# A change to a kernel

A Trainium2 kernel in raw Bass. Each change is traced through the code before it is run; then its result is given, and at the end why.

## The inputs

From the reference program:

~~~python
kernel_name = 'mk_sandwich_d1_jaxref_r8_afa092'
_drawn_inputs = setup_inputs
def setup_inputs(seed: int=0):
    np.random.seed(seed)
    _w = jnp.asarray
    def _L0_attn_setup():
        import jax, jax.numpy as jnp
        import numpy as np
        B, S, E, H = (4, 512, 128, 16)
        D = E // H
        def _phi(x):
            return jax.nn.elu(x) + 1.0
        key = jax.random.key(seed)
        k1, k2, k3 = jax.random.split(key, 3)
        x = jax.random.normal(k1, (B, S, E), dtype=jnp.float32)
        W_qkv = jax.random.normal(k2, (E, 3 * E), dtype=jnp.float32) * E ** (-0.5)
        b_qkv = jnp.zeros((3 * E,), dtype=jnp.float32)
        W_proj = jax.random.normal(k3, (E, E), dtype=jnp.float32) * E ** (-0.5)
        b_proj = jnp.zeros((E,), dtype=jnp.float32)
        return {'x': x, 'W_qkv': W_qkv, 'b_qkv': b_qkv, 'W_proj': W_proj, 'b_proj': b_proj}
    _L0_attn_in = _L0_attn_setup()
    def _L0_ffn_setup():
        import jax, jax.numpy as jnp
        import numpy as np
        EPS = 1e-05
        LN_EPS = 1e-05
        NUM_EXPERTS = 8
        TOP_K = 2
        HIDDEN = 128
        INTER = 256
        def _swiglu(x, wg, wu, wd):
            return jax.nn.silu(x @ wg) * (x @ wu) @ wd
        key = jax.random.key(seed)
        ks = jax.random.split(key, 10)
        B, S, H, I, E = (8, 512, HIDDEN, INTER, NUM_EXPERTS)
        std_h = 1.0 / np.sqrt(H)
        std_i = 1.0 / np.sqrt(I)
        return {'x': jax.random.normal(ks[0], (B, S, H), dtype=jnp.float32), 'ln_scale': jnp.ones((H,), dtype=jnp.float32), 'ln_bias': jnp.zeros((H,), dtype=jnp.float32), 'gate_w': jax.random.normal(ks[1], (E, H), dtype=jnp.float32) * 0.01, 'Wg': jax.random.normal(ks[2], (E, H, I), dtype=jnp.float32) * std_h, 'Wu': jax.random.normal(ks[3], (E, H, I), dtype=jnp.float32) * std_h, 'Wd': jax.random.normal(ks[4], (E, I, H), dtype=jnp.float32) * std_i, 'sWg': jax.random.normal(ks[5], (H, I), dtype=jnp.float32) * std_h, 'sWu': jax.random.normal(ks[6], (H, I), dtype=jnp.float32) * std_h, 'sWd': jax.random.normal(ks[7], (I, H), dtype=jnp.float32) * std_i}
    _L0_ffn_in = _L0_ffn_setup()
    _d = {'L0_attn_x': _L0_attn_in['x'], 'L0_attn_W_qkv': _L0_attn_in['W_qkv'], 'L0_attn_b_qkv': _L0_attn_in['b_qkv'], 'L0_attn_W_proj': _L0_attn_in['W_proj'], 'L0_attn_b_proj': _L0_attn_in['b_proj'], 'L0_ffn_ln_scale': _L0_ffn_in['ln_scale'], 'L0_ffn_ln_bias': _L0_ffn_in['ln_bias'], 'L0_ffn_gate_w': _L0_ffn_in['gate_w'], 'L0_ffn_Wg': _L0_ffn_in['Wg'], 'L0_ffn_Wu': _L0_ffn_in['Wu'], 'L0_ffn_Wd': _L0_ffn_in['Wd'], 'L0_ffn_sWg': _L0_ffn_in['sWg'], 'L0_ffn_sWu': _L0_ffn_in['sWu'], 'L0_ffn_sWd': _L0_ffn_in['sWd']}
    _x0 = _d['L0_attn_x']
    _d['L0_attn_x'] = jax.random.normal(jax.random.fold_in(jax.random.key(seed), 1), (8, 1024, 128), dtype=_x0.dtype)
    del _x0
    return _d
def setup_inputs(seed=0):
    import zlib
    import numpy as np
    out = dict(_drawn_inputs(seed))
    spreads = {'L0_attn_b_qkv': (0.0, 0.1),
     'L0_attn_b_proj': (0.0, 0.1),
     'L0_ffn_ln_scale': (1.0, 0.2),
     'L0_ffn_ln_bias': (0.0, 0.1)}
    factors = {}
    for name, (base, spread) in spreads.items():
        noise = np.random.default_rng([zlib.crc32(name.encode()), seed]).standard_normal(out[name].shape)
        drawn = base * np.exp(spread * noise) if base else spread * noise
        out[name] = jnp.asarray(drawn.astype(out[name].dtype))
    for name, factor in factors.items():
        out[name] = (out[name] * factor).astype(out[name].dtype)
    return out
~~~

## The kernel

This version passes the check below. Parts that the changes do not touch are left out, as marked.

~~~python
import concourse.bass as bass
from concourse import mybir
from contextlib import ExitStack
P = 128
E = 128
B, S = 8, 1024
NT = S // P
HEADS, D = 16, 8
INTER = 256
IC = INTER // P
NE = 8
TOK = B * S
W = 2 * P
CAP = TOK + W
ROW = E + 16
UNITS = 2 * TOK // W + NE
SLOTS = NE * CAP + NE * W
# ... lines 18 to 29 stand in the diff
LN_EPS = 1e-5
EPS = 1e-5
SHIFT = 17
X_STATS_AT = (16, 18, 19, 21, 22, 24, 25, 27)
# ... lines 34 to 51 left out
KEEP = 2 * NT * E + NT
def program(nc, x, w_qkv, b_qkv, w_proj, b_proj, ln_scale, ln_bias, gate_w, wg, wu, wd, swg, swu, swd, out):
    f32, f32r, bf16, i32 = mybir.dt.float32, mybir.dt.float32r, mybir.dt.bfloat16, mybir.dt.int32
    ALU, ACT, AX = mybir.AluOpType, mybir.ActivationFunctionType, mybir.AxisListType
    ds = bass.ds
# ... lines 57 to 59 left out
    slots_dram = nc.dram_tensor("slots_dram", (SLOTS, ROW), f32, kind="Internal").ap()
# ... lines 61 to 63 left out
    with ctx:
        def sb(name, shape, dt=f32):
            return ctx.enter_context(nc.sbuf_tensor(name, shape, dt))
        def pb(name):
            return ctx.enter_context(nc.psum_tensor(name, [P, 512], f32))
        def sem(name):
            return ctx.enter_context(nc.semaphore(name))
# ... lines 71 to 99 left out
        keep = sb("keep", [P, B, KEEP])
# ... lines 101 to 106 left out
        q_e = sb("q_e", [P, 2, 512])
# ... lines 108 to 120 left out
        sum_r, gap_r, mean_r, var_r = (sb(f"{i}_r", [P, 2 * NT]) for i in ("sum", "gap", "mean", "var"))
        ve_a, nt_a, r_a = (sb(f"{i}_a", [P, NT]) for i in ("ve", "nt", "r"))
# ... lines 123 to 125 left out
        ve = sb("ve", [P, 2 * NT])
# ... lines 127 to 142 left out
        esum = sb("esum", [P, NT])
        den = sb("den", [P, NT])
        wden = sb("wden", [P, NT])
        pos = sb("pos", [P, NT, NE])
        slot_f = sb("slot_f", [P, 2 * NT])
# ... lines 148 to 157 stand in the diff
        cnt = sb("cnt", [P, NE])
        tl_i = sb("tl_i", [P, NE], i32)
        tl_s = sb("tl_s", [P, NE], i32)
        tl = sb("tl", [P, NE])
# ... lines 162 to 164 left out
        past = sb("past", [P, UNITS, NE])
        pk_sum = sb("pk_sum", [P, UNITS])
        pk_i = sb("pk_i", [P, UNITS], i32)
        unit_row = sb("unit_row", [P, UNITS], i32)
        unit_e = sb("unit_e", [P, 2 + UNITS])
        unit_ei = sb("unit_ei", [P, UNITS], i32)
        own_terms = sb("own_terms", [P, GROUPS, QU])
        own_f = sb("own_f", [P, GROUPS])
        own_i = sb("own_i", [P, GROUPS], i32)
        before_i = sb("before_i", [P, GROUPS], i32)
        unit_pack = sb("unit_pack", [P, GROUPS], i32)
        unit_ef = sb("unit_ef", [P, UNITS])
        unit_w = sb("unit_w", [P, UNITS], i32)
        pad_f = sb("pad_f", [P, NE])
# ... lines 179 to 185 stand in the diff
        bank_g = [pb("bank_g0"), pb("bank_g1")]
        bank_h = [pb("bank_h0"), pb("bank_h1")]
        ring = [bank_g[0], bank_h[0], bank_g[1], bank_h[1]]
        w_loaded, sw_loaded, ew_loaded = sem("w_loaded"), sem("sw_loaded"), sem("ew_loaded")
# ... lines 190 to 199 left out
        gate_ps, up_ps, y_ps, xbT_ps = sem("gate_ps"), sem("up_ps"), sem("y_ps"), sem("xbT_ps")
        cnt_ps = sem("cnt_ps")
        sgate_ps, sup_ps, sy_ps = sem("sgate_ps"), sem("sup_ps"), sem("sy_ps")
        xnT_sb, q_exp, kv_exp, uT_sb, r_done = sem("xnT_sb"), sem("q_exp"), sem("kv_exp"), sem("uT_sb"), sem("r_done")
        xbT_hi = sem("xbT_hi")
# ... lines 205 to 211 stand in the diff
        dve = sem("dve")
        sp_passed = sem("sp_passed")
        dve_passed, pool_passed = sem("dve_passed"), sem("pool_passed")
        att_sb, pq_sb, pk_sb, kvm_sb = sem("att_sb"), sem("pq_sb"), sem("pk_sb"), sem("kvm_sb")
        x1_done = sem("x1_done")
        r_ready, oh_ready, slots_ready, rc_ready = sem("r_ready"), sem("oh_ready"), sem("slots_ready"), sem("rc_ready")
        hid_sb, xbT_lo, yi_sb = sem("hid_sb"), sem("xbT_lo"), sem("yi_sb")
        w_split = sem("w_split")
        shid_sb = sem("shid_sb")
        pads_ready, table_ready = sem("pads_ready"), sem("table_ready")
# ... lines 222 to 228 stand in the diff
        pair_sum, pair_read = sem("pair_sum"), sem("pair_read")
        def of(b, n, k=0):
            return b * n + k
        def is_int(b):
            return isinstance(b, int)
        def w_unit(i):
            return wgu[0][:, i % WSLOTS * 2:i % WSLOTS * 2 + 2, :]
        def pair(b):
            places = [wgu[1][:, i * NE // 2:(i + 1) * NE // 2, :].bitcast(f32).rearrange("p e n -> p (e n)") for i in range(2)]
            places += [hid_s[:, :, :, :].rearrange("p a c n -> p (a c n)"), pad_rows[:, :, :].rearrange("p e n -> p (e n)")[:, 0:2 * NT * E]]
            return places[b % SLOTS_C].rearrange("p (t c n) -> p t c n", c=2, n=E)
        def late(b):
            return is_int(b) and b >= B - LATE
        def uT_at(b):
            return xnT if is_int(b) and b == B - 1 else uT
        def kept(b, a, z):
            return keep[:, ds(b, 1), a:z].rearrange("p b n -> p (b n)")
        def schedule(step):
            for s in range(B + 2):
                step(s, s % 2)
        def has(b):
            return not is_int(b) or 0 <= b < B
        block = ctx.enter_context(nc.Block())
        @block.sync
        def _(sp):
            def load_x(b):
                if b >= 2:
                    sp.wait_ge(x_loaded[b % 2], 16 * (b // 2))
                sp.dma_start(kept(b, 0, NT * E), x_v[b, :, :]).then_inc(x_loaded[b % 2], 16)
# ... lines 258 to 265 left out
            sp.dma_start(swgu[:, 0:INTER], swg).then_inc(sw_loaded, 16)
            sp.dma_start(swgu[:, INTER:2 * INTER], swu).then_inc(sw_loaded, 16)
            sp.dma_start(swdn[:, :].rearrange("p (c n) -> p c n", c=IC), swd.rearrange("(c p) n -> p c n", p=P)).then_inc(sw_loaded, 16)
            for h in range(2):
                e = slice(h * NE // 2, (h + 1) * NE // 2)
                stage = gu_stage[:, h, :].rearrange("p (e n) -> p e n", e=NE // 2)
                sp.dma_start(stage[:, :, 0:INTER], wg[e, :, :].rearrange("e p n -> p e n")).then_inc(ew_loaded, 16)
                sp.dma_start(stage[:, :, INTER:2 * INTER], wu[e, :, :].rearrange("e p n -> p e n")).then_inc(ew_loaded, 16)
# ... lines 274 to 276 left out
            sp.dma_start(slots_dram[NE * CAP:SLOTS, :].rearrange("(p e) n -> p (e n)", p=P),
                         spare_rows.rearrange("p e n -> p (e n)")).then_inc(spare_in, 16)
            for b in range(2, B):
                if b == 4:
                    sp.wait_ge(spare_in, 16)
                if b == B - 2:
# ... lines 283 to 287 left out
            for e in range(NE):
                row = sp.value_load(pad_i[0:1, e:e + 1], min_val=0, max_val=NE * CAP - W)
                sp.dma_start(slots_dram[ds(row, W), :].rearrange("(p t) n -> p (t n)", t=TILES),
                             pad_rows[:, TILES * e:TILES * e + TILES, :].rearrange("p t n -> p (t n)")).then_inc(pads_in, 16)
            def load_weights(n, i):
                e = sp.value_load(unit_ei[0:1, ds(n, 1)], min_val=0, max_val=NE - 1)
                sp.dma_start(w_unit(i).bitcast(f32).rearrange("p a n -> p (a n)"),
                             wgu_dram[ds(e, 1), :, :, :].rearrange("e p a n -> p (e a n)")).then_inc(w_in[i % WSLOTS], 16)
# ... lines 296 to 302 stand in the diff
                load_weights(i, i)
            sp.wait_ge(pads_in, 16 * NE)
            for lane in lane_out:
                sp.wait_ge(lane, 16 * (2 * NT // LANES) * B)
            for i in range(QU):
                load_unit(i, i)
            with sp.Fori(0, GROUPS - 1) as j:
                for i in range(QU):
                    sp.wait_ge(up_ps, of(j, QU, i + 1))
                    sp.sem_inc(sp_passed, 1)
                    load_weights(j * QU + i + WSLOTS, i)
                    if i % HALF == 0:
                        sp.wait_ge(yi_sb, of(j, 2, i // HALF + 1))
                        sp.sem_inc(sp_passed, 1)
                    load_unit(j * QU + i + QU, i)
            for i in range(QU - WSLOTS):
                sp.wait_ge(up_ps, UNITS - QU + i + 1)
                load_weights(UNITS - QU + i + WSLOTS, i)
            def load_pair(b):
                if b >= SLOTS_C:
# ... lines 323 to 332 stand in the diff
            for b in range(SLOTS_C + 2):
                load_pair(b)
            for b in range(B):
                store(b)
                if b + SLOTS_C + 2 < B:
                    load_pair(b + SLOTS_C + 2)
            sp.wait_ge(stored, 16 * B)
        @block.gpsimd
        def _(pool):
# ... lines 342 to 378 left out
            pool.sem_inc(spares, 1)
# ... lines 380 to 384 left out
            for stage, (hi, lo) in halves:
                g.tensor_tensor(lo, stage, hi.bitcast(f32), ALU.subtract).then_inc(w_split, 1)
            def scatter(k, par):
                pool.wait_ge(slots_ready, k + 1)
                for i in range(2 * NT):
                    t, c = divmod(i, 2)
                    if i % LANES == 0:
                        if k < B - 1 and (k or i):
                            for lane in lane_out:
                                pool.wait_ge(lane, 16 * (k * (2 * NT // LANES) + i // LANES))
                        pool.sem_inc(pool_passed, 1)
                    g.indirect_dma_start(slots_dram, bass.IndirectOffsetOnAxis(ap=slot_i[par][:, c * NT + t:c * NT + t + 1], axis=0),
                                         u_row[par][:, t, :], None).then_inc(lane_out[i % LANES], 16)
            for k in range(B):
                scatter(k, k % 2)
            def scatter_y(n_, i, half):
                h, k = i // HALF, i % HALF
                if k == 0:
                    pool.wait_ge(yi_sb, half)
                for t in range(TILES):
                    pool.wait_ge(y_sb, TILES * n_ + t + 1)
                    pool.sem_inc(pool_passed, 1)
                    at = TILES * k + t
                    g.indirect_dma_start(routed_dram, bass.IndirectOffsetOnAxis(ap=yi[:, h, at:at + 1], axis=0), yb[h][:, at, :], None).then_inc(y_out[h], 16)
# ... lines 409 to 427 stand in the diff
            pe.wait_ge(consts, 1)
            pe.wait_ge(setup_ps, 1)
            mm(bank_h[0][:, 0:NE], ones[:, :], gate_s[:, :], start=True, stop=True)
            mm(bank_h[0][:, NE:2 * NE], ln_bi_w[:, :], gate_t[:, :], start=True, stop=True).then_inc(setup_ps, 1)
            def attn(k, uses):
                pe.wait_ge(kvm_sb, of(k, 1, 1))
                pe.wait_ge(pq_sb, of(k, 2, 2))
                for i in uses:
# ... lines 436 to 439 left out
                    for h in range(2):
                        t = 2 * i + h
                        last = mm(bank_p[i % 2][:, 256 * h:256 * h + E + HEADS], pqT[:, t * P:(t + 1) * P], kvm[:, :], start=True, stop=True)
                    last.then_inc(attn_ps, 1)
            def transpose_xn(f):
                pe.wait_ge(xn_act, of(f, 1, 1))
                for i in range(2):
# ... lines 447 to 456 left out
                    for t in range(4 * i, 4 * i + 4):
                        last = nc.tensor.transpose(bank_t[i][:, (t % 4) * P:(t % 4 + 1) * P], xn[:, t, :], ident[:, :])
                    last.then_inc(xnT_ps, 1)
            def queries(f):
                for i in range(2):
# ... lines 462 to 465 left out
                    mm(bank_p[i][:, :], wqkv[:, 0:E], xnT[:, i * 512:(i + 1) * 512], start=False, stop=True).then_inc(q_ps, 1)
            def keys_values(f):
                for i in range(4):
# ... lines 469 to 472 left out
                    for h in range(2):
# ... lines 474 to 476 left out
                        last = mm(o, xnT[:, t * P:(t + 1) * P], wqkv[:, E:3 * E], start=False, stop=True)
                    last.then_inc(kv_ps, 1)
                for t in range(NT):
                    if t % 2 == 0:
                        pe.wait_ge(pk_sb, of(f, 4, t // 2 + 1))
                    last = mm(bank_t[0][:, 0:E + 1], pk[:, t, :], v1[:, t, :], start=t == 0, stop=t == NT - 1)
                last.then_inc(sum_ps, 1)
            def shared(m, par, stage):
# ... lines 485 to 487 left out
                first = is_int(m) and m == 0 and half == 0
                def gate_up(c, which):
                    bank = ring[(k + 2 * c + which) % 4]
                    last = mm(bank[:, :], swgu[:, which * INTER + c * P:which * INTER + (c + 1) * P], uT_at(m)[:, half * 512:(half + 1) * 512], start=True, stop=True)
                    last.then_inc(sup_ps if which else sgate_ps, 1)
# ... lines 493 to 506 left out
                if stage in (4, 6):
                    pe.wait_ge(shid_sb, of(m, 4, 2 * half + 2))
                    for t in range(4):
                        for c in range(IC):
                            last = mm(ring[k % 4][:, t * P:(t + 1) * P], hid_s[:, half, c, t * P:(t + 1) * P], swdn[:, c * E:(c + 1) * E], start=c == 0, stop=c == IC - 1)
                    last.then_inc(sy_ps, 1)
            def transpose_u(k, par, uses):
                for i in uses:
# ... lines 515 to 517 left out
                    for t in range(4 * i, 4 * i + 4):
                        last = nc.tensor.transpose(bank_t[1 - i][:, (t % 4) * P:(t % 4 + 1) * P], u_row[par][:, t, 0:E], ident[:, :])
                    last.then_inc(uT_ps, 1)
            def logits(k):
                for t in range(NT):
                    if t % 4 == 0:
                        pe.wait_ge(uT_sb, of(k, 2, t // 4 + 1))
                    last = mm(bank_t[1][:, t * NE:(t + 1) * NE], uT_at(k)[:, t * P:(t + 1) * P], gate_c[:, :], start=True, stop=True)
                last.then_inc(logit_ps, 1)
            def ranks(m):
# ... lines 528 to 533 left out
                mm(o[:, 64:128], ones_bf[:, 0:P], total_bf[:, :].unsqueeze(1).to_broadcast([P, NT, NE]), start=False, stop=True).then_inc(rank_ps, 1)
# ... lines 535 to 559 left out
            def late_stages(a, z):
                for i in range(a, z):
                    shared(B - LATE + i // STAGES, (B - LATE + i // STAGES) % 2, i % STAGES)
                    if i == COUNT_AT:
                        pe.wait_ge(oh_ready, B + 1)
                        mm(bank_t[0][:, 0:NE], ones_bf[:, 0:P], total_bf[:, :], start=True, stop=True).then_inc(cnt_ps, 1)
# ... lines 566 to 572 left out
            pe.wait_ge(sy_sb, 2 * B)
# ... lines 574 to 576 left out
            def load_pack(j):
                pe.reg_load(pack_reg, unit_pack[0:1, ds(j, 1)])
            def group_experts():
                at = {i: 3 * (i if i >= 0 else QU + 2 + i) for i in range(-2, QU)}
                number = pe.snap(pack_reg, min_val=0, max_val=(1 << 3 * (QU + 2)) - 1)
# ... lines 582 to 589 stand in the diff
            def gate_up(j, n_, i):
                pe.wait_ge(w_in[i % WSLOTS], j * (16 * QU // WSLOTS) + 16 * (i // WSLOTS) + 16)
                pe.wait_ge(xbT_lo, n_ + 1)
# ... lines 593 to 599 stand in the diff
                pe.wait_ge(hid_sb, n_ + 1)
                if not first:
# ... lines 602 to 628 stand in the diff
            A = nc.scalar.activation
            def xnT_of(f):
                for i in range(2):
                    act.wait_ge(xnT_ps, of(f, 2, i + 1))
                    A(xnT[:, i * 512:(i + 1) * 512], bank_t[i][:, :], ACT.Copy).then_inc(xnT_sb, 1)
            def exps(f):
                for i in range(2):
                    act.wait_ge(q_ps, of(f, 2, i + 1))
                    A(q_e[:, i, :], bank_p[i][:, :], ACT.Exp, bias=minus1[:, 0:1]).then_inc(q_exp, 1)
                for i in range(4):
                    act.wait_ge(kv_ps, of(f, 4, i + 1))
                    o = bank_p[i % 2][:, :].rearrange("p (h n) -> p h n", h=2)
                    A(v1[:, 2 * i:2 * i + 2, 0:E], o[:, :, E:2 * E], ACT.Copy)
                    A(k_e[:, i % 2, :, :], o[:, :, 0:E], ACT.Exp, bias=minus1[:, 0:1]).then_inc(kv_exp, 1)
            def silu_of(n_, i):
                act.wait_ge(gate_ps, n_ + 1)
                A(act_g[:, i, :], bank_g[i][:, :], ACT.Silu).then_inc(silu, 1)
            def u_of(k, par):
                act.wait_ge(norm_done, of(k, 1, 3))
                for t in range(NT // 2, NT):
                    ins = A(u_row[par][:, t, 0:E], kept(k, t * E, (t + 1) * E), ACT.Identity, bias=nb_r[par][:, t:t + 1], scale=r_r[par][:, NT + t:NT + t + 1])
                ins.then_inc(u_act, 1)
            def xn_of(f, par):
                act.wait_ge(norm_done, of(f, 1, 1))
                for t in range(NT):
                    ins = A(xn[:, t, :], kept(f, t * E, (t + 1) * E), ACT.Identity, bias=nb_r[par][:, NT + t:NT + t + 1], scale=r_r[par][:, 2 * NT + t:2 * NT + t + 1])
                ins.then_inc(xn_act, 1)
            def router_exp(m):
                act.wait_ge(r_ready, of(m, 1, 1))
                A(r_exp[:, :, :], r_in[:, :, :], ACT.Exp).then_inc(r_done, 1)
            def uT_of(k, i):
                act.wait_ge(uT_ps, of(k, 2, i + 1))
                A(uT_at(k)[:, i * 512:(i + 1) * 512], bank_t[1 - i][:, :], ACT.Copy).then_inc(uT_sb, 1)
            def step(s, par):
# ... lines 663 to 667 left out
                if is_int(s) and s == B:
# ... lines 669 to 672 left out
                if is_int(k) and k == B - 1:
# ... lines 674 to 689 left out
            def shared(m, par, stage):
                half = 1 if stage in (3, 5, 6) else 0
                k = par * 2 + half
                if stage in (0, 2, 3, 5):
                    c = 1 if stage in (2, 5) else 0
                    act.wait_ge(sgate_ps, of(m, 4, 2 * half + c + 1))
                    if not (is_int(m) and m == 0 and half == 0):
                        act.wait_ge(shid_sb, of(m, 4, 2 * half + c - 1))
                    A(act_s[:, c, :], ring[(k + 2 * c) % 4][:, :], ACT.Silu).then_inc(ssilu, 1)
                if stage in (4, 6):
                    act.wait_ge(sy_ps, of(m, 2, half + 1))
                    A(kept(m, (NT + 4 * half) * E, (NT + 4 * half + 4) * E), ring[k % 4][:, :], ACT.Copy).then_inc(sy_sb, 1)
            def late_stages(a, z):
                for i in range(a, z):
                    shared(B - LATE + i // STAGES, (B - LATE + i // STAGES) % 2, i % STAGES)
            act.wait_ge(setup_ps, 3)
            xn_of(0, 0)
            xnT_of(0)
# ... lines 708 to 714 stand in the diff
                if not first and k == 0:
                    act.wait_ge(y_out[h], j * 16 * NT)
                for t in range(TILES):
                    at = TILES * k + t
# ... lines 719 to 740 stand in the diff
                    for t in range(act_tiles):
                        y = kept(first + h, (NT + t) * E, (NT + t + 1) * E)
                        at = slice(h * NT + t, h * NT + t + 1)
                        ins = A(y, y, ACT.Identity, bias=shift[:, g % 2, at], scale=r_c[:, g % 2, at])
                    ins.then_inc(y_normed, 1)
        @block.vector
        def _(dv):
            v = nc.vector
            base, n = [0], [0]
            def inc(ins):
                n[0] += 1
                ins.then_inc(dve, 1)
                return n[0]
            def wait(k=None):
                dv.wait_ge(dve, base[0] + (n[0] if k is None else k))
# ... lines 756 to 758 left out
            def rsqrt(dst, var, t):
                k = inc(v.tensor_scalar(dst.bitcast(i32), var.bitcast(i32), -0.5, float(0x5f3759df), ALU.mult, ALU.add))
                yield
                for _ in range(3):
                    wait(k)
                    k = inc(v.tensor_tensor(t, dst, dst, ALU.mult))
                    yield
                    wait(k)
                    k = inc(v.scalar_tensor_tensor(out=t, in0=t, scalar=-0.5, in1=var, op0=ALU.mult, op1=ALU.mult))
                    yield
                    wait(k)
# ... lines 770 to 788 stand in the diff
                    if t < NT - 1:
                        yield
                return k
            def moments(st, mean2, sums, gap, var, eps, k):
                wait(k)
                inc(v.scalar_tensor_tensor(out=sums, in0=st[:, :, 2], scalar=eps, in1=st[:, :, 5], op0=ALU.add, op1=ALU.add))
                k = inc(v.tensor_tensor(gap, st[:, :, 1], st[:, :, 4], ALU.subtract))
                yield
                inc(v.tensor_tensor(mean2, st[:, :, 1], st[:, :, 4], ALU.add))
                wait(k)
                k = inc(v.scalar_tensor_tensor(out=gap, in0=gap, scalar=0.25, in1=gap, op0=ALU.mult, op1=ALU.mult))
                yield
                wait(k)
                k = inc(v.scalar_tensor_tensor(out=var, in0=sums, scalar=1.0 / E, in1=gap, op0=ALU.mult, op1=ALU.add))
                yield
                wait(k)
# ... lines 805 to 808 left out
            def weights_setup():
                dv.wait_ge(consts, 1)
                dv.wait_ge(w_loaded, 16 * 7)
                inc(v.tensor_scalar(gate_s[:, :], gate_t[:, :], ln_sc[:, 0:1], None, ALU.mult))
                v.tensor_scalar(ln_bi_w[:, :], ones[:, :], ln_bi[:, 0:1], None, ALU.mult).then_inc(setup_ps, 1)
                c = inc(v.tensor_scalar(bias3[0:3, 0:2 * E], bias3[0:3, 0:2 * E], 1.0, None, ALU.add))
                yield
                for i in range(3):
# ... lines 817 to 820 left out
                    c = inc(v.scalar_tensor_tensor(out=bias_acc[0:3, :], in0=bias_part[0:3, :], scalar=ident[0:3, i:i + 1], in1=bias_acc[0:3, :], op0=ALU.mult, op1=ALU.add))
                    yield
                    if i < 2:
                        c = inc(v.tensor_tensor(bias3[0:3, :], bias3[0:3, :], bias_part[0:3, :], ALU.subtract))
# ... lines 825 to 828 left out
                v.tensor_copy(gate_b[:, :], bank_h[0][:, NE:2 * NE])
                v.scalar_tensor_tensor(out=gate_c[:, :], in0=bank_h[0][:, 0:NE], scalar=-1.0 / E, in1=gate_s[:, :], op0=ALU.mult, op1=ALU.add).then_inc(setup_ps, 1)
                yield
            def phi(f):
                for i in range(2):
                    dv.wait_ge(q_exp, of(f, 2, i + 1))
                    v.scalar_tensor_tensor(out=pqT[:, i * 512:(i + 1) * 512], in0=q_e[:, i, :], scalar=1.0, in1=bank_p[i][:, :],
                                           op0=ALU.min, op1=ALU.max).then_inc(pq_sb, 1)
                    yield
                for i in range(4):
                    dv.wait_ge(kv_exp, of(f, 4, i + 1))
                    v.scalar_tensor_tensor(out=pk[:, 2 * i:2 * i + 2, :], in0=k_e[:, i % 2, :, :], scalar=1.0,
                                           in1=bank_p[i % 2][:, :].rearrange("p (h n) -> p h n", h=2)[:, :, 0:E],
# ... lines 842 to 844 left out
                v.tensor_tensor(kvm[:, 0:E].rearrange("p (h m) -> p h m", m=D), bank_t[0][:, 0:E].rearrange("p (h m) -> p h m", m=D),
                                head_mask[:, :].unsqueeze(2).to_broadcast([P, HEADS, D]), ALU.mult)
                v.tensor_scalar(kvm[:, E:E + HEADS], head_mask[:, :], bank_t[0][:, E:E + 1], None, ALU.mult).then_inc(kvm_sb, 1)
                yield
# ... lines 849 to 855 stand in the diff
                        count = of(m, 4, 2 * half + c + 1)
                        dv.wait_ge(ssilu, count)
                        dv.wait_ge(sup_ps, count)
                        if not (is_int(m) and m == 0):
                            dv.wait_ge(sy_ps, of(m, 2, half - 1))
                        v.tensor_tensor(hid_s[:, half, c, :], act_s[:, c, :], ring[(par * 2 + half + 2 * c + 1) % 4][:, :], ALU.mult).then_inc(shid_sb, 1)
                        yield
            def attention(f):
                for i in range(4):
                    dv.wait_ge(attn_ps, of(f, 4, i + 1))
                    a = bank_p[i % 2][:, :].rearrange("p (h n) -> p h n", h=2)
# ... lines 867 to 872 left out
                    for h in range(2):
                        last = v.tensor_tensor(att[:, 2 * i + h, :].rearrange("p (h m) -> p h m", m=D), a[:, h, 0:E].rearrange("p (h m) -> p h m", m=D),
                                               zr[:, i % 2, h, :].unsqueeze(2).to_broadcast([P, HEADS, D]), ALU.mult)
                    last.then_inc(att_sb, 1)
                    yield
                dv.wait_ge(att_sb, of(f, 4, 4))
            def residual(k, par):
                x1 = kept(k, 0, NT * E).rearrange("p (t n) -> p t n", n=E)
                for t in range(NT):
                    last = v.scalar_tensor_tensor(out=x1[:, t, :], in0=att[:, t, :], scalar=r_a[:, t:t + 1], in1=kept(k, t * E, (t + 1) * E), op0=ALU.mult, op1=ALU.add)
                    if t < NT - 1:
                        yield
                last.then_inc(x1_done, 1)
# ... lines 886 to 888 left out
                dv.sem_inc(dve_passed, 1)
                yield from tile_stats(lambda t: x1[:, t, :], lambda t: st_r[par][:, t, :])
            def x_stats(g, par):
                dv.wait_ge(x_loaded[par], (g - par) * 8 + 16)
                dv.sem_inc(dve_passed, 1)
                yield from tile_stats(lambda t: kept(g, t * E, (t + 1) * E), lambda t: st_r[par][:, NT + t, :])
                yield
            def norms(k, g, par):
# ... lines 897 to 908 left out
                if k is not None and (not is_int(k) or k >= 2):
                    for lane in lane_out:
                        dv.wait_ge(lane, 16 * (2 * NT // LANES) * (k - 1))
                    dv.sem_inc(dve_passed, 1)
                v.scalar_tensor_tensor(out=nb_r[par][:, a:z], in0=mean_r[:, a:z], scalar=-0.5, in1=r_r[par][:, NT + a:NT + z], op0=ALU.mult, op1=ALU.mult).then_inc(norm_done, 1)
                yield
            def u_rows(k, par):
# ... lines 916 to 920 left out
                dv.sem_inc(dve_passed, 1)
                for t in range(NT // 2):
                    last = v.tensor_scalar(u_row[par][:, t, 0:E], kept(k, t * E, (t + 1) * E), r_r[par][:, NT + t:NT + t + 1], nb_r[par][:, t:t + 1], ALU.mult, ALU.add)
                    if t < NT // 2 - 1:
                        yield
                last.then_inc(u_dve, 1)
# ... lines 927 to 936 left out
            def router(m, par):
# ... lines 938 to 966 left out
                v.tensor_tensor(r_in[:, :, NE], m2[:, :], m1[:, :], ALU.subtract).then_inc(r_ready, 1)
# ... lines 968 to 988 left out
            def weights(m, par):
# ... lines 990 to 1004 left out
                v.scalar_tensor_tensor(out=u_row[par][:, :, E + 3], in0=r_exp[:, :, NE], scalar=-1.0, in1=wden[:, :], op0=ALU.add, op1=ALU.mult).then_inc(slots_ready, 1)
                yield
            def slots(m, par):
                dv.wait_ge(rank_ps, of(m, 1, 1))
                wait(total_at[0])
                v.tensor_tensor(pos[:, :, :], bank_t[1][:, 64:128].rearrange("p (t e) -> p t e", e=NE), per_e(region[:, :]), ALU.add).then_inc(rank_read, 1)
# ... lines 1011 to 1098 left out
            def final_step(m, par):
# ... lines 1100 to 1111 left out
                dv.wait_ge(slots_ready, B)
# ... lines 1113 to 1120 left out
            def step(s, par):
                if is_int(s) and s == B:
                    final_step(s - 1, 1 - par)
                    return
                side = [(phi(s) if has(s) else nothing(), PHI_AT),
                        (x_first(1, 1) if is_int(s) and s == 0 else x_stats(s + 2, par) if has(s + 2) else nothing(), X_STATS_AT),
# ... lines 1127 to 1130 left out
                if is_int(s) and s == 0:
# ... lines 1132 to 1145 left out
                if i in SETUP_AT:
                    next(setup_strand, None)
            for _ in setup_strand:
                pass
# ... lines 1150 to 1159 stand in the diff
                c = inc(v.tensor_tensor(other[:, h, :].rearrange("p (u t) -> p u t", t=TILES), x_[:, :, E + 1].rearrange("p (u t) -> p u t", t=TILES), own, ALU.not_equal))
                yield
                wait(c)
                c = inc(v.tensor_tensor(yw[:, h, :], other[:, h, :], x_[:, :, E + 3], ALU.mult))
                yield
                wait(c)
                inc(v.tensor_tensor(yi[:, h, :], other[:, h, :], x_[:, :, E], ALU.add))
                c = inc(v.tensor_tensor(yw[:, h, :], yw[:, h, :], x_[:, :, E + 2], ALU.add))
                yield
                wait(c)
                dv.sem_inc(yi_sb, 1)
                yield
            def units(j, first, final):
                for i in range(QU):
# ... lines 1174 to 1186 stand in the diff
                base[0], n[0] = (j - 1) * (2 * 4) + start, 0
                units(j, False, False)
                assert n[0] == 2 * 4
            base[0], n[0] = start + (GROUPS - 2) * 2 * 4, 0
            units(GROUPS - 1, False, True)
# ... lines 1192 to 1213 stand in the diff
                dv.wait_ge(rc_ready, g + 1)
                for h in range(batches):
                    for t in range(act_tiles, NT):
                        y = kept(first + h, (NT + t) * E, (NT + t + 1) * E)
                        at = slice(h * NT + t, h * NT + t + 1)
                        inc(v.tensor_scalar(y, y, r_c[:, g % 2, at], shift[:, g % 2, at], ALU.mult, ALU.add))
            def c_add(g, k):
                first, batches, _ = C_GROUPS[g]
                for b in range(first, first + batches):
                    wait(k)
                    dv.wait_ge(y_normed, b + 1)
                    v.tensor_tensor(kept(b, 0, NT * E), kept(b, 0, NT * E), kept(b, NT * E, 2 * NT * E), ALU.add).then_inc(res_ready, 1)
                    yield
            normed = None
            for g in range(len(C_GROUPS)):
                for _ in c_stats(g):
# ... lines 1230 to 1236 stand in the diff
                for _ in add:
                    pass
                c_norm(g)
                normed = n[0]
            for _ in c_add(len(C_GROUPS) - 1, normed):
# ... lines 1242 to 1244 left out
def kernel(**inputs):
    import numpy as _np
    import concourse.bacc as _bacc
    from concourse import mybir as _mybir
    from concourse.bass_utils import run_bass_kernel_spmd as _run
# ... lines 1250 to 1255 left out
    args.append(nc.dram_tensor("out_dram", (B, S, E), _mybir.dt.float32, kind="ExternalOutput").ap())
# ... lines 1257 to 1259 left out
~~~

## The check

Each version is built for the chip and then run in the instruction-level simulator with its race detector on. The run must end, and the outputs must be finite and agree with the reference within bounds. A version can fail by a data race, a semaphore race, a deadlock, NaN or inf, wrong values, a read of memory that it has not written, or a refusal by the build. The simulator fills memory that was never written with NaN and refuses most reads of bytes that still belong to an earlier tile. The race detector takes semaphore waits and drains, with what follows from them, as order. Queue order serves between TensorE's matmuls and transposes, except in the row-tile case below; on another engine it does not order a compute instruction's write after an earlier compute instruction's read, whatever the distance. It also counts as data races, when nothing orders them, two engines on one PSUM bank and 32-partition quadrant, reads included; two matmuls from different row tiles of one tiling mode into one bank and quadrant; and two Pool instructions in which different Q7 cores both read or both write the same 16 partitions, the cores being counted from each operand's start partition. A wait on an engine's compute instruction covers its earlier compute instructions. Most reads of SBUF or PSUM bytes last written under another tensor's name are refused, padding included.

## Change 1, to the kernel above

~~~diff
--- before.py
+++ after.py
@@ -18,12 +18,11 @@
 PADS = 2 * (NE * W + NE * W)
 TILES = 2
 WSLOTS = 4
+XDEEP = 4
 SLOTS_C = 4
 LANES = 4
-PAIRS_FIRST = 4
-C_ADD_AT = (11, 12)
-POOL_ADDS = 6
-C_GROUPS = ((0, 2, 8), (2, 2, 8), (4, 2, 8), (6, 1, 5), (7, 1, 5))
+C_ADD_AT = (2, 5)
+C_GROUPS = ((0, 1, 8), (1, 2, 8), (3, 2, 8), (5, 2, 8), (7, 1, 4))
 QU = 8
 GROUPS = UNITS // QU
 HALF = QU // 2
@@ -148,10 +147,10 @@
         act_s = sb("act_s", [P, 2, 512])
         hid_s = sb("hid_s", [P, 2, 2, 512])
         act_g = act_s
-        hid = hid_s[:, 0, :, :]
+        hid = hid_s[:, :, :, :].rearrange("p a c n -> p (a c) n")
         xb = u_row
         yb = [att, pk]
-        xbT = [sb("xbT_hi", [P, 2, W], f32r), sb("xbT_lo", [P, 2, W], f32r)]
+        xbT = [sb("xbT_hi", [P, XDEEP, W], f32r), sb("xbT_lo", [P, XDEEP, W], f32r)]
         yi = sb("yi", [P, 2, NT], i32)
         other = sb("other", [P, 2, NT])
         yw = sb("yw", [P, 2, NT])
@@ -179,7 +178,6 @@
         pad_i = sb("pad_i", [P, NE], i32)
         shift = sb("shift", [P, 2, 2 * NT])
         st_c = sb("st_c", [P, 2 * NT, 6])
-        mv_c = sb("mv_c", [P, 2 * NT, 2])
         r_c = sb("r_c", [P, 2, 2 * NT])
         bank_t = [pb("bank_t0"), pb("bank_t1")]
         bank_p = [pb("bank_p0"), pb("bank_p1")]
@@ -205,7 +203,6 @@
         ssilu, sy_sb = sem("ssilu"), sem("sy_sb")
         silu, y_sb = sem("silu"), sem("y_sb")
         y_normed = sem("y_normed")
-        pool_added = sem("pool_added")
         norm_done = sem("norm_done")
         u_dve, u_act, xn_act = sem("u_dve"), sem("u_act"), sem("xn_act")
         logit_read, rank_read = sem("logit_read"), sem("rank_read")
@@ -222,7 +219,7 @@
         res_ready = sem("res_ready")
         lane_out = [sem("lane_out0"), sem("lane_out1"), sem("lane_out2"), sem("lane_out3")]
         pads_in = sem("pads_in")
-        xb_in = [sem("xb_in0"), sem("xb_in1")]
+        xb_in = [sem(f"xb_in{i}") for i in range(QU)]
         y_out = [sem("y_out0"), sem("y_out1")]
         stored = sem("stored")
         pair_in = [sem(f"pair_in{i}") for i in range(SLOTS_C)]
@@ -296,7 +293,7 @@
             def load_unit(n, i):
                 row = sp.value_load(unit_row[0:1, ds(n, 1)], min_val=0, max_val=SLOTS - W)
                 sp.dma_start(xb[i // HALF][:, TILES * (i % HALF):TILES * (i % HALF) + TILES, :],
-                             slots_dram[ds(row, W), :].rearrange("(p t) n -> p t n", t=TILES)).then_inc(xb_in[i // HALF], 16)
+                             slots_dram[ds(row, W), :].rearrange("(p t) n -> p t n", t=TILES)).then_inc(xb_in[i], 16)
             sp.wait_ge(table_ready, 1)
             sp.wait_ge(w_out, 32)
             for i in range(WSLOTS):
@@ -323,10 +320,7 @@
                     sp.wait_ge(pair_read, b - SLOTS_C + 1)
                 sp.dma_start(pair(b).rearrange("p t c n -> p (t c n)"), routed_v[b, :, :]).then_inc(pair_in[b % SLOTS_C], 16)
             def store(b):
-                if b < POOL_ADDS:
-                    sp.wait_ge(pool_added, b + 1)
-                else:
-                    sp.wait_ge(res_ready, b - POOL_ADDS + 1)
+                sp.wait_ge(res_ready, b + 1)
                 sp.dma_start(out_v[b, :, :], kept(b, 0, NT * E)).then_inc(stored, 16)
             for i in range(2):
                 sp.wait_ge(y_out[i], 16 * NT * GROUPS)
@@ -409,19 +403,6 @@
             with pool.Fori(0, GROUPS) as j:
                 for i in range(QU):
                     scatter_y(j * QU + i, i, j * 2 + (i // HALF + 1))
-            def add_pair(b):
-                pool.wait_ge(pair_in[b % SLOTS_C], 16 * (b // SLOTS_C + 1))
-                pool.sem_inc(pool_passed, 1)
-                g.tensor_tensor(pair(b)[:, :, 0, :], pair(b)[:, :, 0, :], pair(b)[:, :, 1, :], ALU.add).then_inc(pair_sum, 1)
-            def add_x1(b):
-                pool.wait_ge(y_normed, b + 1)
-                g.tensor_tensor(kept(b, 0, NT * E), kept(b, 0, NT * E), kept(b, NT * E, 2 * NT * E), ALU.add).then_inc(pool_added, 1)
-            for b in range(PAIRS_FIRST):
-                add_pair(b)
-            for b in range(POOL_ADDS):
-                if b + PAIRS_FIRST < B:
-                    add_pair(b + PAIRS_FIRST)
-                add_x1(b)
         @block.tensor
         def _(pe):
             mm = nc.tensor.matmul
@@ -582,8 +563,7 @@
                 return {i: ((number >> at[i]) & (NE - 1)).with_bounds(min_val=0, max_val=NE - 1) for i in at}
             def transpose_x(j, i):
                 k = i % QU
-                if k % HALF == 0:
-                    pe.wait_ge(xb_in[k // HALF], (j + i // QU) * 16 * HALF + 16 * HALF)
+                pe.wait_ge(xb_in[k], (j + i // QU) * 16 + 16)
                 for t in range(TILES):
                     last = nc.tensor.transpose(bank_t[i % 2][:, t * P:(t + 1) * P], xb[k // HALF][:, TILES * (k % HALF) + t, 0:E], ident[:, :])
                 last.then_inc(xbT_ps, 1)
@@ -593,7 +573,7 @@
                 for bank, which, done in ((bank_g, 0, gate_ps), (bank_p, 1, up_ps)):
                     for c in range(IC):
                         for a, x_ in ((0, 0), (0, 1), (1, 0)):
-                            last = mm(bank[i % 2][:, c * W:(c + 1) * W], w_unit(i)[:, a, which * INTER + c * P:which * INTER + (c + 1) * P], xbT[x_][:, i % 2, :],
+                            last = mm(bank[i % 2][:, c * W:(c + 1) * W], w_unit(i)[:, a, which * INTER + c * P:which * INTER + (c + 1) * P], xbT[x_][:, i % XDEEP, :],
                                       start=a + x_ == 0, stop=a == 1)
                     last.then_inc(done, 1)
             def down(n_, i, e, first):
@@ -602,27 +582,29 @@
                     pe.wait_ge(y_sb, TILES * n_ - TILES)
                 for t in range(TILES):
                     for c in range(IC):
-                        last = mm(bank_h[i % 2][:, t * E:(t + 1) * E], hid[:, i % 2, c * W + t * P:c * W + (t + 1) * P],
+                        last = mm(bank_h[i % 2][:, t * E:(t + 1) * E], hid[:, i % XDEEP, c * W + t * P:c * W + (t + 1) * P],
                                   wdn[:, ds(e, 1), c * E:(c + 1) * E].rearrange("p e n -> p (e n)"), start=c == 0, stop=c == IC - 1)
                 last.then_inc(y_ps, 1)
             def group(j, first, final):
                 e = group_experts()
                 for i in range(QU):
                     n_ = j * QU + i
-                    if not (final and i == QU - 1):
-                        transpose_x(j, i + 1)
+                    if not (final and i >= QU - 2):
+                        transpose_x(j, i + 2)
                     gate_up(j, n_, i)
                     if i == PACK_AT and not final:
                         load_pack(j + 1)
-                    if not first or i >= 1:
-                        down(n_ - 1, (i - 1) % QU, e[i - 1], first and i < 3)
+                    if not first or i >= 2:
+                        down(n_ - 2, (i - 2) % QU, e[i - 2], first and i < 4)
                 return e
             load_pack(0)
             transpose_x(0, 0)
+            transpose_x(0, 1)
             group(0, True, False)
             with pe.Fori(1, GROUPS - 1) as j:
                 group(j, False, False)
             e = group(GROUPS - 1, False, True)
+            down(UNITS - 2, QU - 2, e[QU - 2], False)
             down(UNITS - 1, QU - 1, e[QU - 1], False)
         @block.scalar
         def _(act):
@@ -708,7 +690,7 @@
             schedule(step)
             def x_hi(n_, i):
                 act.wait_ge(xbT_ps, n_ + 1)
-                A(xbT[0][:, i, :], bank_t[i][:, 0:W], ACT.Copy).then_inc(xbT_hi, 1)
+                A(xbT[0][:, i % XDEEP, :], bank_t[i % 2][:, 0:W], ACT.Copy).then_inc(xbT_hi, 1)
             def y_of(n_, i, j, first):
                 h, k = i // HALF, i % HALF
                 act.wait_ge(y_ps, n_ + 1)
@@ -719,22 +701,26 @@
                     A(yb[h][:, at, :], bank_h[i % 2][:, t * E:(t + 1) * E], ACT.Copy, scale=yw[:, h, at:at + 1]).then_inc(y_sb, 1)
             def unit(j, i, first, final):
                 n_ = j * QU + i
-                if not final:
-                    x_hi(n_ + 1, (i + 1) % 2)
+                if not (final and i >= QU - 2):
+                    x_hi(n_ + 2, i + 2)
                 silu_of(n_, i % 2)
-                if i:
-                    y_of(n_ - 1, i - 1, j, first)
+                if i >= 2:
+                    y_of(n_ - 2, i - 2, j, first)
                 elif not first:
-                    y_of(n_ - 1, QU - 1, j - 1, False)
+                    y_of(n_ - 2, QU - 2 + i, j - 1, is_int(j) and j == 1)
             x_hi(0, 0)
+            x_hi(1, 1)
             for i in range(QU):
                 unit(0, i, True, False)
-            with act.Fori(1, GROUPS - 1) as j:
+            for i in range(QU):
+                unit(1, i, False, False)
+            with act.Fori(2, GROUPS - 1) as j:
                 for i in range(QU):
                     unit(j, i, False, False)
             for i in range(QU):
-                unit(GROUPS - 1, i, False, i == QU - 1)
-            y_of(UNITS - 1, QU - 1, GROUPS - 1, False)
+                unit(GROUPS - 1, i, False, True)
+            for i in range(QU - 2, QU):
+                y_of(UNITS - QU + i, i, GROUPS - 1, False)
             for g, (first, batches, act_tiles) in enumerate(C_GROUPS):
                 act.wait_ge(rc_ready, g + 1)
                 for h in range(batches):
@@ -770,19 +756,6 @@
                     k = inc(v.scalar_tensor_tensor(out=dst, in0=t, scalar=1.5, in1=dst, op0=ALU.add, op1=ALU.mult))
                     yield
                 wait(k)
-            def stats(src, st, mv, ve, tiles=NT):
-                for t in range(tiles):
-                    k = inc(v.bn_stats(st[:, t, :], src(t)))
-                    yield
-                wait(k)
-                dv.sem_inc(dve_passed, 1)
-                for t in range(tiles):
-                    k = inc(v.bn_aggr(mv[:, t, :], st[:, t, :]))
-                    yield
-                wait(k)
-                k = inc(v.tensor_scalar(ve, mv[:, 0:tiles, 1], LN_EPS, None, ALU.add))
-                yield
-                wait(k)
             def tile_stats(src, st):
                 for t in range(NT):
                     k = inc(v.bn_stats(st(t), src(t)))
@@ -849,7 +822,7 @@
             def hidden(n_, i):
                 dv.wait_ge(silu, n_ + 1)
                 dv.wait_ge(up_ps, n_ + 1)
-                v.tensor_tensor(hid[:, i, :], act_g[:, i, :], bank_p[i][:, :], ALU.mult).then_inc(hid_sb, 1)
+                v.tensor_tensor(hid[:, i % XDEEP, :], act_g[:, i % 2, :], bank_p[i % 2][:, :], ALU.mult).then_inc(hid_sb, 1)
             def products(m, par):
                 for half in range(2):
                     for c in range(2):
@@ -1150,10 +1123,11 @@
             schedule(step)
             def x_lo(n_, i):
                 dv.wait_ge(xbT_hi, n_ + 1)
-                v.tensor_tensor(xbT[1][:, i, :], bank_t[i][:, 0:W], xbT[0][:, i, :].bitcast(f32), ALU.subtract).then_inc(xbT_lo, 1)
+                v.tensor_tensor(xbT[1][:, i % XDEEP, :], bank_t[i % 2][:, 0:W], xbT[0][:, i % XDEEP, :].bitcast(f32), ALU.subtract).then_inc(xbT_lo, 1)
             def tails(j, h, first):
                 x_ = xb[h]
-                dv.wait_ge(xb_in[h], j * 16 * HALF + 16 * HALF)
+                for k in range(h * HALF, (h + 1) * HALF):
+                    dv.wait_ge(xb_in[k], j * 16 + 16)
                 if not first:
                     dv.wait_ge(y_out[h], j * 16 * NT)
                 own = unit_ef[:, ds(j * QU + h * HALF, HALF)].unsqueeze(2).to_broadcast([P, HALF, TILES])
@@ -1174,13 +1148,13 @@
                     n_ = j * QU + i
                     t = tails(j, i // HALF, first) if i % HALF == 0 else iter(())
                     next(t, None)
-                    if not (final and i == QU - 1):
-                        x_lo(n_ + 1, (i + 1) % 2)
+                    if not (final and i >= QU - 2):
+                        x_lo(n_ + 2, i + 2)
                     for _ in t:
                         pass
-                    hidden(n_, i % 2)
-            dv.wait_ge(xb_in[0], 16 * HALF)
+                    hidden(n_, i)
             x_lo(0, 0)
+            x_lo(1, 1)
             units(0, True, False)
             start = base[0] + n[0]
             with dv.Fori(1, GROUPS - 1) as j:
@@ -1192,22 +1166,28 @@
             def c_stats(g):
                 first, batches, _ = C_GROUPS[g]
                 for b in range(first, first + batches):
+                    dv.wait_ge(pair_in[b % SLOTS_C], 16 * (b // SLOTS_C + 1))
+                    v.tensor_tensor(pair(b)[:, :, 0, :], pair(b)[:, :, 0, :], pair(b)[:, :, 1, :], ALU.add).then_inc(pair_sum, 1)
                     dv.wait_ge(pair_sum, b + 1)
                     shared = kept(b, NT * E, 2 * NT * E).rearrange("p (t n) -> p t n", n=E)
                     v.tensor_tensor(shared, shared, pair(b)[:, :, 0, :], ALU.add).then_inc(pair_read, 1)
                 dv.wait_ge(pair_read, first + batches)
                 dv.sem_inc(dve_passed, 1)
-                yield from stats(lambda t: kept(first + t // NT, (NT + t % NT) * E, (NT + t % NT + 1) * E), st_c, mv_c, ve[:, 0:batches * NT], batches * NT)
+                n_t = batches * NT
+                for t in range(n_t):
+                    c = inc(v.bn_stats(st_c[:, t, :], kept(first + t // NT, (NT + t % NT) * E, (NT + t % NT + 1) * E)))
+                    yield
+                yield from moments(st_c[:, 0:n_t, :], mean_r[:, 0:n_t], sum_r[:, 0:n_t], gap_r[:, 0:n_t], ve[:, 0:n_t], E * LN_EPS, c)
             def c_scale(g):
                 first, batches, _ = C_GROUPS[g]
                 n_t = batches * NT
                 r, z = r_c[:, g % 2, 0:n_t], shift[:, g % 2, 0:n_t]
                 yield from rsqrt(r, ve[:, 0:n_t], nt_[:, 0:n_t])
-                c = inc(v.tensor_tensor(z, mv_c[:, 0:n_t, 0], r, ALU.mult))
+                c = inc(v.scalar_tensor_tensor(out=z, in0=mean_r[:, 0:n_t], scalar=-0.5, in1=r, op0=ALU.mult, op1=ALU.mult))
                 yield
                 wait(c)
                 z = z.rearrange("p (b t) -> p b t", b=batches)
-                v.tensor_tensor(z, keep[:, first:first + batches, 2 * NT * E:KEEP], z, ALU.subtract).then_inc(rc_ready, 1)
+                v.tensor_tensor(z, keep[:, first:first + batches, 2 * NT * E:KEEP], z, ALU.add).then_inc(rc_ready, 1)
                 yield
             def c_norm(g):
                 first, batches, act_tiles = C_GROUPS[g]
@@ -1230,7 +1210,7 @@
                     pass
                 if g >= 2:
                     dv.wait_ge(y_normed, C_GROUPS[g - 1][0])
-                add = c_add(g - 1, normed) if g and C_GROUPS[g - 1][0] >= POOL_ADDS else iter(())
+                add = c_add(g - 1, normed) if g else iter(())
                 for i, _ in enumerate(c_scale(g)):
                     if i in C_ADD_AT:
                         next(add, None)
~~~

### Trace

**Step 1. The diff, hunk by hunk.**
- Constants: `XDEEP = 4` is new. `C_GROUPS` and `C_ADD_AT` are regrouped, and the Pool constants go.
- Buffers: `hid` becomes all of `hid_s` as 4 slots of 512. Both `xbT` tensors go from 2 to 4 slots of W. `mv_c` goes.
- Semaphores: `pool_added` goes, and `xb_in` becomes 8 semaphores, one per unit of a group.
- SP: `load_unit` increments `xb_in[i]`, and `store` waits on `res_ready` alone.
- Pool: `add_pair` and `add_x1` go.
- PE: `transpose_x` waits on `xb_in[k]`. Transposes run two units ahead, and `down` runs two units behind. The banks stay `bank_t`, `bank_g`, `bank_p`, `bank_h`, each indexed `i % 2`.
- ACT: `x_hi` runs two ahead and `y_of` two behind, with unit group 1 peeled.
- DVE: `x_lo` runs two ahead, `hidden` writes `hid[i % XDEEP]`, and `tails` waits on four semaphores. The C phase takes the pair sums, uses `moments`, and does all the adds.

**Step 2. Sizes and loading.** UNITS = 16384/256 + 8 = 72, QU = 8, GROUPS = 9. `xbT` grows by 2 tensors × 2 slots × 256 × 4 = 4096 bytes per partition, and `mv_c` returns 16 × 2 × 4 = 128. The total cannot be formed from the printed lines. On `xb_in[k]`, unit k of group j is the (j+1)-th load, so the count is 16(j+1). `pe.wait_ge(xb_in[k], (j + i // QU) * 16 + 16)` for j=0, i=8 gives 32 on `xb_in[0]`, which is group 1's first load. The counts agree. With one load per semaphore per group, each wait needs that load's full increment.

**Step 3. Can a transpose overwrite a PSUM bank that is still being read?** The whole printed body of `transpose_x` has one wait, `pe.wait_ge(xb_in[k], ...)`, then writes `bank_t[i % 2]` and increments `xbT_ps`. The readers of `bank_t[i % 2]` are ACT's `A(xbT[0][:, i % XDEEP, :], bank_t[i % 2][:, 0:W], ACT.Copy)` and DVE's `x_lo`, which subtracts from `bank_t[i % 2][:, 0:W]`.

In the old order, iteration n issued transpose n+1 after `gate_up(n-1)`, whose `pe.wait_ge(xbT_lo, n_ + 1)` had seen x_lo of unit n-1 finish. Unit n-1 was the previous user of that bank, so the gate stood.

In the new order, by hand:
- `transpose_x(0, 0)` writes `bank_t[0]`.
- `transpose_x(0, 1)` writes `bank_t[1]`.
- `group(0, True, False)`, i=0: `transpose_x(j, i + 2)` is unit 2 and writes `bank_t[0]` again.
- Only after it does `gate_up(0, 0, 0)` wait for `xbT_lo >= 1`.

PE has waited on nothing from ACT or DVE about unit 0 between the first and third of these.

**Step 4. Does the load semaphore order them indirectly?** On the first trip SP issues `for i in range(QU): load_unit(i, i)` with no wait between the loads. `xb_in[2]` reaching 16 therefore says only that unit 2's rows landed. It carries nothing of `x_hi(0, 0)` or `x_lo(0, 0)`. ACT's `x_hi(0, 0)` waits for `xbT_ps >= 1`, which comes after the first transpose, and unit 2's transpose may start directly behind unit 1's. The write and the two reads of `bank_t[0]` are unordered on all 128 partitions.

**Step 5. Does a later wait close it in the middle?** Take unit n and transpose n+2. The last PE waits before it are `xbT_lo >= n` from `gate_up(n-1)` and, from `down(n-3)`, `hid_sb >= n-2` and `y_sb >= 2(n-4)`. In DVE's loop, `x_lo(n_ + 2, i + 2)` precedes `hidden(n_, i)`, so `hid_sb >= n-2` covers x_lo up to unit n-1 only. On ACT, y_of of unit n-5 is issued after x_hi of unit n-1. All three stop one unit short: unit n's readers are the ones that hold `bank_t[n % 2]`. The gap repeats in the steady loop.

**Step 6. Do the gate and up banks keep their order?** `gate_up(n)` writes `bank_g[n % 2]` and `bank_p[n % 2]`, last read by the Silu and `hidden` of unit n-2. Its wait `xbT_lo >= n+1` covers x_lo of unit n. DVE now issues that in iteration n-2 before `hidden(n-2)`, where formerly it came in iteration n-1, after it. `down(n-3)` proves only `hidden(n-3)`. Hence `gate_up(2)` may write `bank_p[0]` while `hidden(0, 0)` reads it, and `bank_g[0]` has the same gap against `silu_of(0, 0)`. By the same route `act_g[:, 0, :]` can be rewritten by Silu 2 before `hidden(0)` has read it. This is a second group of unordered pairs.

**Step 7. The four-deep SBUF slots.** `x_hi` of unit n+2 overwrites the slot of unit n-2. It waits for transpose n+2, which PE issues after `gate_up(n-1)`, and the Trainium skill's TensorE page says MATMULs start and complete in program order, so the old matmul reads are over; `x_lo`'s read of the slot is covered by `gate_up(n-1)`'s `xbT_lo` wait. `hidden(n)` reuses the slot of `down(n-4)`; `up_ps >= n+1` follows `down(n-3)` on PE, which settles it. `bank_h` is held by `pe.wait_ge(y_sb, TILES * n_ - TILES)`, which proves y_of(n-2).

**Step 8. Can the pipeline hang?** Unit 0's transposes need only loads, x_hi needs `xbT_ps`, x_lo needs `xbT_hi`, `gate_up(0)` needs `xbT_lo >= 1`, and `down(0)` in iteration 2 needs `hid_sb >= 1`. ACT's y_of(0) in unit 2 follows from `y_ps`. At the end, two `down` calls and two `y_of` calls drain units 70 and 71. Nothing here waits in a cycle.

**Step 9. The C phase.** The removed Pool adds took the waits on `pair_in` and `y_normed` with them. `c_stats` waits on `pair_in[b % SLOTS_C]`, and `c_add` waits on `y_normed` before incrementing `res_ready`. Since `add` now covers every g ≥ 1 and the last group follows the loop, eight increments meet `store`'s `b + 1`. The sign agrees too: `mean_r` is a sum of two halves, scaled by -0.5 and then added.

**Step 10. Ranking.** The first fault met is unit 2's transpose into `bank_t[0]`, unordered against unit 0's ACT and DVE reads. It is missing on every schedule, since no wait exists. The bank_g/bank_p gap comes next. Corrupt values could follow, but the race detector should report the unordered access first. The forecast is a data race.

Verdict before the run: it fails with a data race (chance of passing: 3 in 100).

### Result

The version failed with a data race.

~~~text
PsumBankConflict: PSUM bank conflict (core 0): PE WRITE(bank_t0) and the earlier Activation READ(bank_t0) both use PSUM bank 0, partitions 0-31, and nothing orders them: the earlier instruction is Activation instruction #265 and engine PE is only synchronized with Activation instructions through #264.
Prior Instruction I-4096 : ACT Activation wait:S[xbT_ps]>=1 out=[dt.float32r@xbT_hi_set:[[1024, 128], [1, 256]]] in=[dt.float32@bank_t0_set:[[512, 128], [1, 256]], 0, 1, 0] func=ActivationFunctionType.Copy  update:S[xbT_hi]++1
Current Instruction I-2638 :  PE Matmult wait:S[xb_in2]>=16 out=[dt.float32@bank_t0_set:[[512, 128], [1, 128]]] in=[dt.float32@ident_set:[[128, 128], [1, 128]], dt.float32@u_row0_set+576:[[1152, 128], [1, 128]]] start_tensor_calc=True stop_tensor_calc=True is_transpose=True tile_size=(128, 128) tile_position=(0, 0) 
~~~

## Trying a fix

Step 3 found it: PE's transpose of unit 2, released by `xb_in2`>=16, overwrites `bank_t0` beside Activation #265, unit 0's `x_hi`; PE knows Activation only through #264. The repair needs `xbT_lo` before each reuse, and, for step 6's gap, `hid_sb` before `gate_up`.

~~~diff
--- before.py
+++ after.py
@@ -591,5 +591,8 @@
                     n_ = j * QU + i
                     if not (final and i >= QU - 2):
+                        pe.wait_ge(xbT_lo, n_ + 1)
                         transpose_x(j, i + 2)
+                    if not first or i >= 2:
+                        pe.wait_ge(hid_sb, n_ - 1)
                     gate_up(j, n_, i)
                     if i == PACK_AT and not final:
~~~

`xbT_lo` at n+1 proves `x_lo` of unit n, which itself waited for `x_hi`, so both readers of the bank are done. `hid_sb` at n-1 proves `hidden` and Silu of unit n-2, freeing `bank_g`, `bank_p` and `act_g`. DVE issues both before PE needs them, so no cycle appears. No buffer grows. The remaining risk is a fault in the C phase or in left-out lines, such as the packed expert table. Chance of passing: 88 in 100.

The patched version passed the check.

The run confirms the two waits together and tested neither alone; the patched version was not run on a chip. They cure the bank reuse. The `hid_sb` wait also holds the `bank_g` matmuls behind `hidden`, though Silu is that bank's reader. A `silu` wait for `bank_g` and `hid_sb` for `bank_p` would be narrower, but then, while `act_g` keeps two slots, Silu needs an order behind `hidden`, such as its own `hid_sb` wait, before it rewrites `act_g`.

## Why change 1 failed

The deciding rule, in the message and the Trainium skill's PSUM page, is that two engines on one bank and quadrant need an order. Before the change, `gate_up`'s `xbT_lo` wait for the bank's previous user came ahead of the transpose and supplied it. That page reports an error status and wrong data when a TensorE write meets a ScalarE read, and a late `x_lo` would read overwritten data. A chip is exposed too; not run.

The trace in hindsight. Step 3 decided it, and step 4 closed the one way out by showing that `xb_in[2]` says nothing about ACT. Step 5's counts hold: `xbT_lo >= n`, `hid_sb >= n-2` and `y_sb >= 2(n-4)` all stop at unit n-1.

Step 6's second fault is not in the message, and no run showed it alone. The patched version orders those pairs too. Steps 8 and 9 were not tested by the failing run; the patched version's pass agrees with them, though it adds two waits on PE. Step 2's space total rested on left-out lines; the build got past it.

To carry over. When a software pipeline is deepened from one unit ahead to two over PSUM banks that still alternate by `i % 2`, recount, for each write into a bank, which unit's reads the waits before it prove done. A write that stays in place needs the recount too: `gate_up` kept its place and its `xbT_lo` wait, but that wait no longer covers `hidden` of unit n-2 once `x_lo` is issued ahead of it. Deeper SBUF slots do not cover the banks.
